# A change to a kernel

A Trainium2 kernel in raw Bass. Each change is traced through the code before it is run; then its result is given, and at the end why.

## The inputs

The reference program's inputs, by name, type and shape:

~~~text
x: float32 [4, 1024, 1024]
ctx_512: float32 [4, 1024, 256]
L0_xattn_W_k: float32 [256, 256]
L0_xattn_b_k: float32 [256]
L0_xattn_ln_gamma: float32 [1024]
L0_xattn_ln_beta: float32 [1024]
L0_ffn_gate_w: float32 [1024, 8]
L0_ffn_w1: float32 [8, 1024, 3584]
L0_ffn_w2: float32 [8, 3584, 1024]
L0_ffn_w3: float32 [8, 1024, 3584]
~~~

## The kernel

This version passes the check below. Parts that the changes do not touch are left out, as marked.

~~~python
import concourse.bass as bass
from concourse import mybir
from contextlib import ExitStack
F32 = mybir.dt.float32
F32R = mybir.dt.float32r
I32 = mybir.dt.int32
U32 = mybir.dt.uint32
ALU = mybir.AluOpType
ACT = mybir.ActivationFunctionType
AX = mybir.AxisListType
P = 128
BATCH, SEQ, D = 4, 1024, 1024
CD = 256
E, M = 8, 3584
T = BATCH * SEQ
KT = D // P
MT = M // P
BANK = 512
UNIT = 4
UNITS = SEQ // (UNIT * P)
BT = SEQ // P
LIST = T
NOROW = T
SB = 3
PADROW = E * LIST
TAB = PADROW + 2 * BT * P
SLOTS = (2 * T // P + E + 2 * E) // SB
META = 32
assert SLOTS < META
LN_EPS, SIM_EPS = 1e-5, 1e-6
SIM_SCALE = 1024 ** -0.5
class Chain:
    def __init__(self, eng, sem, base, per_pass):
        self.eng, self.sem, self.base, self.n, self.per_pass = eng, sem, base, 0, per_pass
    def __call__(self, ins):
        self.n += 1
        ins.then_inc(self.sem, 1)
        self.eng.wait_ge(self.sem, self.base + self.n)
    def close(self):
        assert self.n == self.per_pass, (self.n, self.per_pass)
def attend_and_route(nc, x, ctx_in, W_k, b_k, gamma, beta, gate_w, x1_out, x2_rows, table, meta):
    with ExitStack() as st:
        def sb(name, shape, dt=F32):
            return st.enter_context(nc.sbuf_tensor(name, shape, dt))
        def sem(name):
            return st.enter_context(nc.semaphore(name))
# ... lines 47 to 57 left out
        before = sb("before", [P, P])
# ... lines 59 to 102 left out
        ebase = sb("ebase", [P, E])
# ... lines 104 to 106 left out
        c8 = sb("c8", [P, 12, E])
        i8 = sb("i8", [P, 2, E], I32)
        sidx = sb("sidx", [1, META, E], I32)
        sl = sb("sl", [1, 8, META, E])
        metaf = sb("metaf", [1, 4, META])
        ring = st.enter_context(nc.psum_tensor("ring", [P, 2, BANK], F32))
        simp = st.enter_context(nc.psum_tensor("simp", [P, 2, D], F32))
        rout = st.enter_context(nc.psum_tensor("rout", [P, BANK], F32))
# ... lines 115 to 146 left out
        s_dv = sem("s_dv")
# ... lines 148 to 154 left out
        def _(sp):
            def load_x(tile, u):
                sp.dma_start(xin[:, u, :, :], xr[bass.ds(tile, UNIT)].rearrange("t p d -> p t d")
                             ).then_inc(s_xin[u], 16)
            def load_ctx(b):
                sp.dma_start(ctxt[:, :, :], ctxr[bass.ds(b, 1)].rearrange("b p t c -> p (b t) c")
                             ).then_inc(s_ctx, 16)
            sp.dma_start(wk_in[:, :, :], W_k.rearrange("(a p) c -> p a c", p=P)).then_inc(s_const, 16)
            load_ctx(0)
            load_x(0, 0)
            sp.dma_start(bk_row[:, :], b_k.rearrange("(a n) -> a n", a=1)).then_inc(s_const, 16)
            sp.dma_start(gam[:, :], gamma.partition_broadcast(P)).then_inc(s_const, 16)
            sp.dma_start(bet[:, :], beta.partition_broadcast(P)).then_inc(s_const, 16)
            sp.dma_start(gw[:, :, :], gate_w.rearrange("(k p) e -> p k e", p=P)).then_inc(s_const, 16)
            load_x(UNIT, 1)
            def body(b, last):
                if not last:
                    sp.wait_ge(s_ev, b * RING_B + RING_PRE)
                    load_ctx(b + 1)
                for what, t in BODY[last]:
                    if what == "x1":
                        sp.wait_ge(s_x1, b * BT + t + 1)
                        sp.dma_start(outr[bass.ds(b * BT + t, 1)].rearrange("t p d -> (t p) d"),
                                     x1[:, t % 2, :]).then_inc(s_st[t % 2], 16)
                        if t % UNIT == UNIT - 1 and not last:
                            load_x(b * BT + t - (UNIT - 1) + BT, t // UNIT)
                    elif what == "x2":
                        sp.wait_ge(s_x2, b * BT + t + 1)
                        sp.dma_start(x2r[bass.ds(b * BT + t, 1)].rearrange("t p d -> (t p) d"),
                                     x2[:, t % 2, :]).then_inc(s_st[t % 2], 16)
            with sp.Fori(0, BATCH - 1) as b:
                body(b, False)
            body(BATCH - 1, True)
            for i in range(2):
                sp.wait_ge(s_st[i], BATCH * BT // 2 * 32 + 32)
# ... lines 190 to 244 left out
            def body(b, last):
                step = Chain(pool, s_pq, b * POOL_STEPS + POOL_PRE, POOL_STEPS - (POOL_PRE if last else 0))
                sets = 0
                for what, t in BODY[last]:
                    rstd(step, b, what, t)
                    if what in ("x1", "x2") and sets < 2 * BT:
                        scatter(sets)
                        sets += 1
                assert sets == 2 * BT
                step.close()
                pool.wait_ge(s_rec, b + 1)
                nc.gpsimd.tensor_tensor(rowid[:, :], rowid[:, :], seqs[:, :], ALU.add).then_inc(s_row, 1)
# ... lines 257 to 269 left out
            def turn(n, g0, source):
                pe.wait_ge(s_ev, g0 + n - 1)
                for j, a in enumerate(source):
                    mm = pe.transpose(ring[:, n % 2, j * P:(j + 1) * P], a, ident[:, :])
                mm.then_inc(s_ring, 1)
# ... lines 275 to 340 left out
            def body(b, last):
                n = 0
                for what, t in BODY[last]:
                    n = stage(b, b * RING_B + RING_PRE, n, what, t, AFTER[last])
                pe.wait_ge(s_both, b + 1)
                pe.matmul(rkp[:, :, :], before[:, :], both[:, :, :], start=True, stop=False)
                for q in range(BT):
                    mm = pe.matmul(rkp[:, q + 1:BT + 1, :], onesm[:, :],
                                   both[:, q:q + 1, :].to_broadcast([P, BT - q, E]), start=False, stop=(q == BT - 1))
                mm.then_inc(s_rk, 1)
# ... lines 351 to 365 left out
            def put(g0, n, out, in_):
                act.wait_ge(s_ring, g0 + n + 1)
                nc.scalar.activation(out, in_, ACT.Copy).then_inc(s_ev, 1)
                return n + 1
# ... lines 370 to 398 left out
            def body(b, last):
                n = 0
                for what, t in BODY[last]:
                    n = stage(b, b * RING_B + RING_PRE, n, what, t)
                act.wait_ge(s_lgr, b + 1)
                nc.scalar.activation(pr[:, :, :], lg[:, :, :], ACT.Exp).then_inc(s_pe, 1)
# ... lines 405 to 414 left out
        def _(dve):
            V = nc.vector
# ... lines 417 to 476 left out
            def route(step, b):
                def wide(a):
                    return a.unsqueeze(2).to_broadcast([P, BT, E])
                def pref_b():
                    return preff[:, :].unsqueeze(1).to_broadcast([P, BT, E])
                dve.wait_ge(s_lg, b * BT + BT)
                step(V.tensor_reduce(m1[:, :], lgp, AX.X, ALU.max))
                V.tensor_tensor(lg[:, :, :], lgp, wide(m1[:, :]), ALU.subtract).then_inc(s_lgr, 1)
                dve.wait_ge(s_pe, b + 1)
                step(V.tensor_reduce(msum[:, :], pr[:, :, :], AX.X, ALU.add))
# ... lines 487 to 497 left out
                choose(m2[:, :], oh2[:, :, :])
                V.tensor_tensor(both[:, 0:BT, :], oh1[:, :, :], oh2[:, :, :], ALU.add).then_inc(s_both, 1)
                step(V.tensor_tensor(msum[:, :], m1[:, :], m2[:, :], ALU.add))
                step(V.reciprocal(mk[:, :], msum[:, :]))
# ... lines 502 to 513 left out
            for what, t in PROLOGUE:
                stage(None, 0, what, t, AFTER_PRE.get(("turn1", t - 2)))
            def body(b, last):
                step = Chain(dve, s_dv, b * DV_STEPS, DV_STEPS)
                for what, t in BODY[last]:
                    turned = AFTER[last].get(("turn1", t - 2), 0)
                    stage(step, b, what, t, b * RING_B + RING_PRE + turned)
                route(step, b)
                step.close()
            with dve.Fori(0, BATCH - 1) as b:
                body(b, False)
            body(BATCH - 1, True)
            step = Chain(dve, s_dv, BATCH * DV_STEPS, 38)
            cnt, has, blk, nsl, two, end, beg, th = (c8[:, i, :] for i in range(8))
            tmp, tm2 = c8[:, 8, :], c8[:, 9, :]
            step(V.tensor_tensor(cnt, lbase[:, :], ebase[:, :], ALU.subtract))
            step(V.tensor_scalar(has, cnt, 1.0, None, ALU.min))
# ... lines 531 to 536 left out
            step(V.tensor_scalar(i8[:, 1, :], i8[:, 0, :], 8, None, ALU.logical_shift_right))
            step(V.tensor_copy(nsl, i8[:, 1, :]))
            step(V.scalar_tensor_tensor(out=two, in0=nsl, scalar=3.0, in1=blk, op0=ALU.mult, op1=ALU.subtract))
            step(V.tensor_tensor(th, nsl, two, ALU.subtract))
            step(V.tensor_copy(tmp, nsl))
            step(V.tensor_copy(tm2[:, 0:1], tmp[:, 0:1]))
            step(V.tensor_tensor(tm2[:, 1:E], tmp[:, 1:E], tmp[:, 0:E - 1], ALU.add))
            step(V.tensor_copy(tmp[:, 0:2], tm2[:, 0:2]))
            step(V.tensor_tensor(tmp[:, 2:E], tm2[:, 2:E], tm2[:, 0:E - 2], ALU.add))
            step(V.tensor_copy(end[:, 0:4], tmp[:, 0:4]))
            step(V.tensor_tensor(end[:, 4:E], tmp[:, 4:E], tmp[:, 0:E - 4], ALU.add))
            step(V.tensor_tensor(beg, end, nsl, ALU.subtract))
            def by_slot(a):
                return a[0:1, :].unsqueeze(1).to_broadcast([1, META, E])
            s_i, mine, i_in, over, t_a, t_b = (sl[:, i, :, :] for i in range(6))
            step(V.tensor_copy(s_i, sidx[:, :, :]))
            step(V.tensor_tensor(t_a, s_i, by_slot(beg), ALU.is_ge))
            step(V.tensor_tensor(t_b, s_i, by_slot(end), ALU.is_lt))
            step(V.tensor_tensor(mine, t_a, t_b, ALU.mult))
            step(V.tensor_tensor(i_in, s_i, by_slot(beg), ALU.subtract))
            step(V.tensor_tensor(over, i_in, by_slot(th), ALU.subtract))
            step(V.tensor_scalar(t_a, over, 0.0, float(-P), ALU.max, ALU.mult))
            step(V.scalar_tensor_tensor(out=t_a, in0=i_in, scalar=float(SB * P), in1=t_a, op0=ALU.mult, op1=ALU.add))
            step(V.tensor_tensor(t_a, t_a, by_slot(ebase[:, :]), ALU.add))
            step(V.tensor_tensor(t_a, t_a, mine, ALU.mult))
            step(V.tensor_reduce(metaf[:, 1, :], t_a, AX.X, ALU.add))
            step(V.tensor_scalar(t_b, over, 0.0, None, ALU.is_ge))
            step(V.tensor_scalar(t_b, t_b, -1.0, float(SB), ALU.mult, ALU.add))
            step(V.tensor_tensor(t_b, t_b, mine, ALU.mult))
            step(V.tensor_reduce(metaf[:, 3, :], t_b, AX.X, ALU.add))
            step(V.tensor_tensor(t_a, mine, by_slot(eidf[:, :]), ALU.mult))
            step(V.tensor_reduce(metaf[:, 0, :], t_a, AX.X, ALU.add))
            is3, pl = sl[:, 6, :, 0], sl[:, 7, :, 0]
            V.tensor_scalar(is3, metaf[:, 3, :], float(SB), None, ALU.is_equal)
            step(V.tensor_scalar(pl, metaf[:, 1, :], float(2 * P - PADROW), None, ALU.add))
            V.tensor_tensor(pl, pl, is3, ALU.mult).then_inc(s_dv, 1)
            dve.wait_ge(s_dv, BATCH * DV_STEPS + 39)
            V.tensor_scalar(metaf[:, 2, :], pl, float(PADROW), None, ALU.add).then_inc(s_dv, 1)
            dve.wait_ge(s_dv, BATCH * DV_STEPS + 40)
            V.tensor_copy(meta[:, :, :], metaf[:, :, :]).then_inc(s_dv, 1)
            step.close()
UNIT_STEPS = [("scores", 0, 0), ("exp", 0, 0), ("sim", 0, 2), ("stats", 0, 2), ("x1", 0, 0), ("scores", 0, 1),
              ("exp", 0, 1), ("sim", 0, 3), ("xstats", 1, 0), ("x2", 0, 0), ("turn2", 0, 0), ("norm", 1, 0),
# ... lines 580 to 584 left out
              ("sim", 1, 1), ("stats", 1, 1), ("turn2", 0, 3), ("logits", 0, 3)]
def unit_order(u, last):
    next_batch = u == UNITS - 1
    return [(what, (u + later) * UNIT + r) for what, later, r in UNIT_STEPS
            if not (what in ("ctxT", "kvT", "kv") and not next_batch) and not (later and next_batch and last)]
def ring_after(steps):
    size = {"ctxT": 4, "kvT": 4, "kv": 4, "turn1": 2, "outA": 1, "outB": 1, "turn2": 2}
    n, after = 0, {}
    for step in steps:
        n += size.get(step[0], 0)
        after[step] = n
    return n, after
PROLOGUE = [("ctxT", 0), ("kvT", 0), ("xstats", 0), ("norm", 0), ("norm", 1),
            ("turn1", 0), ("turn1", 1), ("kv", 0), ("norm", 2), ("norm", 3), ("turn1", 2), ("turn1", 3), ("outA", 0), ("outB", 0), ("sim", 0), ("stats", 0), ("sim", 1), ("stats", 1)]
BODY = {last: [step for u in range(UNITS) for step in unit_order(u, last)] for last in (False, True)}
AFTER = {last: ring_after(BODY[last])[1] for last in (False, True)}
RING_PRE, AFTER_PRE = ring_after([("turn2", -1)] + PROLOGUE)
RING_B = ring_after(BODY[False])[0]
POOL_PRE = 3
POOL_STEPS = UNITS + 2 * BT
DV_STEPS = 2 * BT + 1 + 3 + 5 + 1 + 5 + 2 + 2 + 1 + 4 + 1
def experts(nc, w1, w3, w2, out, x2_rows, table, meta):
    STEP4 = MT // 4 - 1
    with ExitStack() as st:
        def sb(name, shape, dt=F32):
            return st.enter_context(nc.sbuf_tensor(name, shape, dt))
        def sem(name):
            return st.enter_context(nc.semaphore(name))
# ... lines 613 to 616 left out
        hi2 = [sb(f"hi2_{i}", [P, D], F32R) for i in range(2)]
        lo2 = [sb(f"lo2_{i}", [P, D], F32R) for i in range(2)]
# ... lines 619 to 623 left out
        hhi = [sb(f"hhi_{i}", [P, SB * P], F32R) for i in range(2)]
        hlo = [sb(f"hlo_{i}", [P, SB * P], F32R) for i in range(2)]
        y = sb("y", [P, SB, D])
        id_g = sb("id_g", [P, SB, 2], I32)
        id_s = sb("id_s", [P, SB, 2], I32)
        ident = sb("ident2", [P, P])
        ticks = sb("ticks", [P, 2])
        p1 = st.enter_context(nc.psum_tensor("p1", [P, BANK], F32))
        p3 = st.enter_context(nc.psum_tensor("p3", [P, BANK], F32))
        acc = st.enter_context(nc.psum_tensor("acc", [P, SB, D], F32))
        s_raw13 = [sem(f"s_raw13_{i}") for i in range(2)]
        s_raw2 = [sem(f"s_raw2_{i}") for i in range(2)]
        s_hi13 = sem("s_hi13")
        s_lo13 = sem("s_lo13")
        s_hi2 = sem("s_hi2")
        s_lo2 = sem("s_lo2")
        s_h1 = sem("s_h1")
        s_h3 = sem("s_h3")
        s_sil = sem("s_sil")
        s_hid = sem("s_hid")
        s_hhi = sem("s_hhi")
        s_hlo = sem("s_hlo")
# ... lines 646 to 649 left out
        s_ya = sem("s_ya")
        s_yd = sem("s_yd")
        s_idg = sem("s_idg")
        s_ids = sem("s_ids")
        s_xg = sem("s_xg")
        s_sc = sem("s_sc")
        s_id = sem("s_id")
        s_tick = sem("s_tick")
        out_rows = out.rearrange("b s d -> (b s) d")
        w1v = w1.rearrange("e (k p) m -> e p k m", p=P)
        w3v = w3.rearrange("e (k p) m -> e p k m", p=P)
        w2v = w2.rearrange("e (m p) d -> e p m d", p=P)
        block = st.enter_context(nc.Block())
        def slot_value(eng, row, s, most):
            return eng.value_load(meta[0:1, row, bass.ds(s, 1)], min_val=0, max_val=most)
        @block.sync
        def _(sp):
            def load(e, pair, parity, s):
                if not (isinstance(pair, int) and pair == 0 and isinstance(s, int)):
                    sp.wait_ge(s_lo13, s * MT + pair * 2 - 2)
                sp.dma_start(raw13[parity][:, 0], w1v[bass.ds(e, 1), :, :, bass.ds(pair * 2 * P, 2 * P)].rearrange(
                    "e p k m -> (e p) k m")).then_inc(s_raw13[parity], 16)
                sp.dma_start(raw13[parity][:, 1], w3v[bass.ds(e, 1), :, :, bass.ds(pair * 2 * P, 2 * P)].rearrange(
                    "e p k m -> (e p) k m")).then_inc(s_raw13[parity], 16)
                if not (isinstance(pair, int) and pair == 0 and isinstance(s, int)):
                    sp.wait_ge(s_lo2, s * MT + pair * 2 - 2)
                sp.dma_start(raw2[parity][:, :, :], w2v[bass.ds(e, 1), :, bass.ds(pair * 2, 2), :].rearrange(
                    "e p m d -> (e p) m d")).then_inc(s_raw2[parity], 16)
            e0 = slot_value(sp, 0, 0, E - 1)
            load(e0, 0, 0, 0)
            with sp.Fori(0, SLOTS) as s:
                nb = slot_value(sp, 3, s, SB)
                with sp.If(nb >= 2):
                    e = slot_value(sp, 0, s, E - 1)
                    with sp.Fori(0, MT // 4 - 1) as i:
                        load(e, i * 2 + 1, 1, s)
                        load(e, i * 2 + 2, 0, s)
                    load(e, MT // 2 - 1, 1, s)
                nxt = slot_value(sp, 3, s + 1, SB)
                with sp.If(nxt >= 2):
                    e = slot_value(sp, 0, s + 1, E - 1)
                    load(e, 0, 0, s + 1)
        @block.scalar
        def _(act):
            def split13(s, fills, par4):
                j, half = par4 // 2, par4 % 2
                act.wait_ge(s_raw13[j], (s * (MT // 4) + fills) * 32)
                nc.scalar.activation(hi13[par4 % 2][:, :, :, :].rearrange("p a k c -> p (a k) c"),
                                     raw13[j][:, :, :, half * P:(half + 1) * P].rearrange("p a k c -> p (a k) c"),
                                     ACT.Copy).then_inc(s_hi13, 1)
            def tile(s, base, q, quad, last):
                g = s * MT + base
                if not last:
                    act.wait_ge(s_h3, g + q)
                    split13(s, quad + (1 if q == 3 else 0), (q + 1) % 4)
                act.wait_ge(s_h1, g + q + 1)
                act.wait_ge(s_hid, g + q)
                nc.scalar.activation(sil[:, :], p1[:, 0:SB * P], ACT.Silu).then_inc(s_sil, 1)
                act.wait_ge(s_raw2[q // 2], (s * (MT // 4) + quad) * 16)
                nc.scalar.activation(hi2[q % 2][:, :], raw2[q // 2][:, q % 2, :], ACT.Copy).then_inc(s_hi2, 1)
                act.wait_ge(s_hid, g + q + 1)
                nc.scalar.activation(hhi[q % 2][:, :], hid[:, :], ACT.Copy).then_inc(s_hhi, 1)
            def rows_split(n):
                for q in range(2 * SB):
                    blk, k = q // 2, 4 * (q % 2)
                    act.wait_ge(s_t, n * (2 * SB) + q + 1)
                    nc.scalar.activation(xhi[:, k:k + 4, blk * P:(blk + 1) * P],
                                         (p1, p3)[q % 2][:, :].rearrange("p (k i) -> p k i", k=4),
                                         ACT.Copy).then_inc(s_thi, 1)
            rows_split(0)
            split13(0, 1, 0)
            with act.Fori(0, SLOTS) as s:
                nb = slot_value(act, 3, s, SB)
                nxt = slot_value(act, 3, s + 1, SB)
                with act.If(nb >= 2):
                    with act.Fori(0, STEP4) as i:
                        for q in range(4):
                            tile(s, i * 4, q, i + 1, False)
                    for q in range(4):
                        tile(s, STEP4 * 4, q, STEP4 + 1, q == 3)
                    rows_split(s + 1)
                with act.If(nxt >= 2):
                    split13(s + 1, 1, 0)
                with act.If(nb >= 2):
                    act.wait_ge(s_ids, s * 32 + 32)
                    act.wait_ge(s_out, s + 1)
                    act.wait_ge(s_sc, s * (SB * 16))
                    for j in range(SB):
                        last = nc.scalar.activation(y[:, j, 0:BANK], acc[:, j, 0:BANK], ACT.Copy,
                                                    scale=id_s[:, j, 1:2].bitcast(F32))
                    last.then_inc(s_ya, 1)
        @block.vector
        def _(dve):
            V = nc.vector
            def split13(s, m, par4):
                j, half = par4 // 2, par4 % 2
                g = s * MT + m
                dve.wait_ge(s_hi13, g + 1)
                V.tensor_tensor(lo13[par4 % 2][:, :, :, :].rearrange("p a k c -> p (a k) c"),
                                raw13[j][:, :, :, half * P:(half + 1) * P].rearrange("p a k c -> p (a k) c"),
                                hi13[par4 % 2][:, :, :, :].rearrange("p a k c -> p (a k) c").bitcast(F32),
                                ALU.subtract).then_inc(s_lo13, 1)
            def tile(s, base, q, last):
                g = s * MT + base
                if not last:
                    split13(s, base + (q + 1), (q + 1) % 4)
                dve.wait_ge(s_h3, g + q + 1)
                dve.wait_ge(s_sil, g + q + 1)
                dve.wait_ge(s_hlo, g + q)
                V.tensor_tensor(hid[:, :], sil[:, :], p3[:, 0:SB * P], ALU.mult).then_inc(s_hid, 1)
                dve.wait_ge(s_hi2, g + q + 1)
                V.tensor_tensor(lo2[q % 2][:, :], raw2[q // 2][:, q % 2, :], hi2[q % 2][:, :].bitcast(F32),
                                ALU.subtract).then_inc(s_lo2, 1)
                dve.wait_ge(s_hhi, g + q + 1)
                V.tensor_tensor(hlo[q % 2][:, :], hid[:, :], hhi[q % 2][:, :].bitcast(F32),
                                ALU.subtract).then_inc(s_hlo, 1)
            def rows_split(n):
                for q in range(2 * SB):
                    blk, k = q // 2, 4 * (q % 2)
                    dve.wait_ge(s_thi, n * (2 * SB) + q + 1)
                    V.tensor_tensor(xlo[:, k:k + 4, blk * P:(blk + 1) * P],
                                    (p1, p3)[q % 2][:, :].rearrange("p (k i) -> p k i", k=4),
                                    xhi[:, k:k + 4, blk * P:(blk + 1) * P].bitcast(F32),
                                    ALU.subtract).then_inc(s_tlo, 1)
            rows_split(0)
            split13(0, 0, 0)
            with dve.Fori(0, SLOTS) as s:
                nb = slot_value(dve, 3, s, SB)
                nxt = slot_value(dve, 3, s + 1, SB)
                with dve.If(nb >= 2):
                    with dve.Fori(0, STEP4) as i:
                        for q in range(4):
                            tile(s, i * 4, q, False)
                    for q in range(4):
                        tile(s, STEP4 * 4, q, q == 3)
                    rows_split(s + 1)
                with dve.If(nxt >= 2):
                    split13(s + 1, 0, 0)
                with dve.If(nb >= 2):
                    dve.wait_ge(s_ids, s * 32 + 32)
                    dve.wait_ge(s_out, s + 1)
                    dve.wait_ge(s_sc, s * (SB * 16))
                    for j in range(SB):
                        last = V.tensor_scalar(y[:, j, BANK:D], acc[:, j, BANK:D], id_s[:, j, 1:2].bitcast(F32), None,
                                               ALU.mult)
                    last.then_inc(s_yd, 1)
        @block.tensor
        def _(pe):
            def hidden(s, m, par, nb, after_rows):
                g = s * MT + m
                n = nb * P
                pe.wait_ge(s_lo13, g + 1)
                if after_rows:
                    pe.wait_ge(s_tlo, s * (2 * SB) + 2 * SB)
                else:
                    pe.wait_ge(s_sil, g)
                for a, (bank, done) in enumerate(((p1, s_h1), (p3, s_h3))):
                    if a == 1 and not after_rows:
                        pe.wait_ge(s_hid, g)
                    for k in range(KT):
                        pe.matmul(bank[:, 0:n], hi13[par][:, a, k, :], xhi[:, k, 0:n], start=(k == 0), stop=False)
                        pe.matmul(bank[:, 0:n], hi13[par][:, a, k, :], xlo[:, k, 0:n], start=False, stop=False)
                        mm = pe.matmul(bank[:, 0:n], lo13[par][:, a, k, :], xhi[:, k, 0:n], start=False,
                                       stop=(k == KT - 1))
                    mm.then_inc(done, 1)
            def down(s, m, par, nb, first, last, blocks=None):
                g = s * MT + m
                pe.wait_ge(s_hlo, g + 1)
                pe.wait_ge(s_lo2, g + 1)
                for j in blocks if blocks is not None else range(nb):
                    for h in range(2):
                        o = acc[:, j, h * BANK:(h + 1) * BANK]
                        rows, cols = slice(j * P, (j + 1) * P), slice(h * BANK, (h + 1) * BANK)
                        pe.matmul(o, hhi[par][:, rows], hi2[par][:, cols], start=first, stop=False)
                        pe.matmul(o, hhi[par][:, rows], lo2[par][:, cols], start=False, stop=False)
                        mm = pe.matmul(o, hlo[par][:, rows], hi2[par][:, cols], start=False, stop=last)
                return mm
            def turn(n, q, first=False):
                blk, k = q // 2, 4 * (q % 2)
                if q == 0:
                    pe.wait_ge(s_xg, n * (SB * 16) + SB * 16)
                if q >= 2:
                    pe.wait_ge(s_tlo, n * (2 * SB) + q - 1)
                elif not first:
                    pe.wait_ge((s_sil, s_hid)[q], n * MT)
                for j in range(4):
                    mm = pe.transpose((p1, p3)[q % 2][:, j * P:(j + 1) * P], xg[:, blk, (k + j) * P:(k + j + 1) * P],
                                      ident[:, :])
                mm.then_inc(s_t, 1)
            def slot(s, nb):
                hidden(s, 0, 0, nb, True)
                hidden(s, 1, 1, nb, False)
                pe.wait_ge(s_ya, s)
                pe.wait_ge(s_yd, s)
                down(s, 0, 0, nb, True, False)
                with pe.Fori(0, MT // 2 - 1) as i:
                    for j in range(2):
                        hidden(s, i * 2 + (2 + j), j, nb, False)
                        down(s, i * 2 + (1 + j), 1 - j, nb, False, False)
                turn(s + 1, 0)
                turn(s + 1, 1)
                down(s, MT - 1, 1, nb, False, True, [0])
                turn(s + 1, 2)
                turn(s + 1, 3)
                mm = down(s, MT - 1, 1, nb, False, True, range(1, nb))
                mm.then_inc(s_out, 1)
                turn(s + 1, 4)
                turn(s + 1, 5)
            pe.wait_ge(s_id, 2)
            for h in range(2):
                for c in range(4):
                    pe.transpose(acc[:, SB - 1, h * BANK + c * P:h * BANK + (c + 1) * P], ident[:, :], ident[:, :])
            for q in range(2 * SB):
                turn(0, q, first=True)
            with pe.Fori(0, SLOTS) as s:
                nb = slot_value(pe, 3, s, SB)
                with pe.If(nb == 3):
                    slot(s, 3)
                with pe.If(nb == 2):
                    slot(s, 2)
        @block.gpsimd
        def _(pool):
            pool.memset(ident[:, :], 1.0).then_inc(s_id, 1)
            pool.wait_ge(s_id, 1)
            nc.gpsimd.affine_select(out=ident[:, :], in_=ident[:, :], compare_op=ALU.is_equal, fill=0.0,
                                    base=0, pattern=[[1, P]], channel_multiplier=-1).then_inc(s_id, 1)
            def records(s, to, done):
                place = slot_value(pool, 1, s, E * LIST)
                third = slot_value(pool, 2, s, E * LIST)
                pool.dma_start(to[:, 0:2, :], table[bass.ds(place, 2 * P), :].rearrange("(j p) c -> p j c", p=P)
                               ).then_inc(done, 16)
                pool.dma_start(to[:, 2, :], table[bass.ds(third, P), :]).then_inc(done, 16)
            def tick(n):
                pool.wait_ge(s_tick, n + 1)
                nc.gpsimd.tensor_tensor(ticks[:, 0:1], ticks[:, 0:1], ticks[:, 1:2], ALU.add).then_inc(s_tick, 1)
            def gather(n, ticked):
                records(n, id_g, s_idg)
                pool.wait_ge(s_idg, n * 32 + 32)
                tick(ticked)
                for j in range(SB):
                    pool.indirect_dma_start(out=xg[:, j, :], out_offset=None, in_=x2_rows,
                                            in_offset=bass.IndirectOffsetOnAxis(ap=id_g[:, j, 0:1], axis=0)
                                            ).then_inc(s_xg, 16)
            nc.gpsimd.memset(ticks[:, :], 0.0).then_inc(s_tick, 1)
            gather(0, 0)
            with pool.Fori(0, SLOTS) as s:
                nb = slot_value(pool, 3, s, SB)
                with pool.If(nb >= 2):
                    pool.wait_ge(s_t, s * (2 * SB) + 2 * SB)
                    pool.wait_ge(s_xg, s * (SB * 16) + SB * 16)
                    gather(s + 1, s * 2 + 1)
                    records(s, id_s, s_ids)
                    pool.wait_ge(s_ids, s * 32 + 32)
                    pool.wait_ge(s_ya, s + 1)
                    pool.wait_ge(s_yd, s + 1)
                    tick(s * 2 + 2)
                    for j in range(SB):
                        pool.indirect_dma_start(
                            out=out_rows, out_offset=bass.IndirectOffsetOnAxis(ap=id_s[:, j, 0:1], axis=0),
                            in_=y[:, j, :], in_offset=None, compute_op=ALU.add, bounds_check=T - 1,
                            oob_is_err=False).then_inc(s_sc, 16)
                    pool.wait_ge(s_sc, s * (SB * 16) + SB * 16)
def moe_kernel(nc, x, ctx_in, W_k, b_k, gamma, beta, gate_w, w1, w2, w3, out):
    x2_rows = nc.dram_tensor("x2_rows", [T + 1, D], F32, kind="Internal").ap()
    table = nc.dram_tensor("table", [TAB, 2], I32, kind="Internal").ap()
    with nc.sbuf_tensor("meta", [1, 4, META], I32) as meta:
        attend_and_route(nc, x, ctx_in, W_k, b_k, gamma, beta, gate_w, out, x2_rows, table, meta)
        experts(nc, w1, w3, w2, out, x2_rows, table, meta)
_INS = ['x', 'ctx_512', 'L0_xattn_W_k', 'L0_xattn_b_k', 'L0_xattn_ln_gamma', 'L0_xattn_ln_beta', 'L0_ffn_gate_w',
        'L0_ffn_w1', 'L0_ffn_w2', 'L0_ffn_w3']
def kernel(**inputs):
# ... lines 921 to 925 left out
    for name in _INS:
        a = _np.ascontiguousarray(inputs[name])
        arrays[f"in_{name}"] = a
        args.append(nc.dram_tensor(f"in_{name}", a.shape, mybir.dt.from_np(a.dtype), kind="ExternalInput").ap())
    args.append(nc.dram_tensor("out_x", (BATCH, SEQ, D), F32, kind="ExternalOutput").ap())
# ... lines 931 to 934 left out
~~~

## The check

Each version is built for the chip and then run in the instruction-level simulator with its race detector on. The run must end, and the outputs must be finite and agree with the reference within bounds. A version can fail by a data race, a semaphore race, a deadlock, NaN or inf, wrong values, a read of memory that it has not written, or a refusal by the build. The simulator fills memory that was never written with NaN and refuses most reads of bytes that still belong to an earlier tile. The race detector takes semaphore waits and drains, with what follows from them, as order. Queue order serves between TensorE's matmuls and transposes, except in the row-tile case below; on another engine it does not order a compute instruction's write after an earlier compute instruction's read, whatever the distance. It also counts as data races, when nothing orders them, two engines on one PSUM bank and 32-partition quadrant, reads included; two matmuls from different row tiles of one tiling mode into one bank and quadrant; and two Pool instructions in which different Q7 cores both read or both write the same 16 partitions, the cores being counted from each operand's start partition. A wait on an engine's compute instruction covers its earlier compute instructions. Most reads of SBUF or PSUM bytes last written under another tensor's name are refused, padding included.

## Change 1, to the kernel above

~~~diff
--- before.py
+++ after.py
@@ -26,6 +26,9 @@
 TAB = PADROW + 2 * BT * P
 SLOTS = (2 * T // P + E + 2 * E) // SB
 META = 32
+META_STEPS = 45
+GROUP = 32
+WIDTHS = range(2 * P // GROUP, SB * P // GROUP + 1)
 assert SLOTS < META
 LN_EPS, SIM_EPS = 1e-5, 1e-6
 SIM_SCALE = 1024 ** -0.5
@@ -108,6 +111,7 @@
         i8 = sb("i8", [P, 2, E], I32)
         sidx = sb("sidx", [1, META, E], I32)
         sl = sb("sl", [1, 8, META, E])
+        im = sb("im", [1, 2, META], I32)
         metaf = sb("metaf", [1, 4, META])
         ring = st.enter_context(nc.psum_tensor("ring", [P, 2, BANK], F32))
         simp = st.enter_context(nc.psum_tensor("simp", [P, 2, D], F32))
@@ -523,8 +527,8 @@
             with dve.Fori(0, BATCH - 1) as b:
                 body(b, False)
             body(BATCH - 1, True)
-            step = Chain(dve, s_dv, BATCH * DV_STEPS, 38)
-            cnt, has, blk, nsl, two, end, beg, th = (c8[:, i, :] for i in range(8))
+            step = Chain(dve, s_dv, BATCH * DV_STEPS, META_STEPS)
+            cnt, has, blk, nsl, two, end, beg = (c8[:, i, :] for i in range(7))
             tmp, tm2 = c8[:, 8, :], c8[:, 9, :]
             step(V.tensor_tensor(cnt, lbase[:, :], ebase[:, :], ALU.subtract))
             step(V.tensor_scalar(has, cnt, 1.0, None, ALU.min))
@@ -537,10 +541,8 @@
             step(V.tensor_scalar(i8[:, 1, :], i8[:, 0, :], 8, None, ALU.logical_shift_right))
             step(V.tensor_copy(nsl, i8[:, 1, :]))
             step(V.scalar_tensor_tensor(out=two, in0=nsl, scalar=3.0, in1=blk, op0=ALU.mult, op1=ALU.subtract))
-            step(V.tensor_tensor(th, nsl, two, ALU.subtract))
-            step(V.tensor_copy(tmp, nsl))
-            step(V.tensor_copy(tm2[:, 0:1], tmp[:, 0:1]))
-            step(V.tensor_tensor(tm2[:, 1:E], tmp[:, 1:E], tmp[:, 0:E - 1], ALU.add))
+            step(V.tensor_copy(tm2[:, 0:1], nsl[:, 0:1]))
+            step(V.tensor_tensor(tm2[:, 1:E], nsl[:, 1:E], nsl[:, 0:E - 1], ALU.add))
             step(V.tensor_copy(tmp[:, 0:2], tm2[:, 0:2]))
             step(V.tensor_tensor(tmp[:, 2:E], tm2[:, 2:E], tm2[:, 0:E - 2], ALU.add))
             step(V.tensor_copy(end[:, 0:4], tmp[:, 0:4]))
@@ -548,32 +550,38 @@
             step(V.tensor_tensor(beg, end, nsl, ALU.subtract))
             def by_slot(a):
                 return a[0:1, :].unsqueeze(1).to_broadcast([1, META, E])
-            s_i, mine, i_in, over, t_a, t_b = (sl[:, i, :, :] for i in range(6))
+            s_i, mine, i_in, start, t_a, t_b = (sl[:, i, :, :] for i in range(6))
             step(V.tensor_copy(s_i, sidx[:, :, :]))
             step(V.tensor_tensor(t_a, s_i, by_slot(beg), ALU.is_ge))
             step(V.tensor_tensor(t_b, s_i, by_slot(end), ALU.is_lt))
             step(V.tensor_tensor(mine, t_a, t_b, ALU.mult))
             step(V.tensor_tensor(i_in, s_i, by_slot(beg), ALU.subtract))
-            step(V.tensor_tensor(over, i_in, by_slot(th), ALU.subtract))
-            step(V.tensor_scalar(t_a, over, 0.0, float(-P), ALU.max, ALU.mult))
-            step(V.scalar_tensor_tensor(out=t_a, in0=i_in, scalar=float(SB * P), in1=t_a, op0=ALU.mult, op1=ALU.add))
-            step(V.tensor_tensor(t_a, t_a, by_slot(ebase[:, :]), ALU.add))
+            step(V.tensor_tensor(t_a, i_in, by_slot(two), ALU.min))
+            step(V.scalar_tensor_tensor(out=start, in0=i_in, scalar=float(SB), in1=t_a, op0=ALU.mult,
+                                        op1=ALU.subtract))
+            step(V.scalar_tensor_tensor(out=t_a, in0=start, scalar=float(P), in1=by_slot(ebase[:, :]), op0=ALU.mult,
+                                        op1=ALU.add))
             step(V.tensor_tensor(t_a, t_a, mine, ALU.mult))
             step(V.tensor_reduce(metaf[:, 1, :], t_a, AX.X, ALU.add))
-            step(V.tensor_scalar(t_b, over, 0.0, None, ALU.is_ge))
-            step(V.tensor_scalar(t_b, t_b, -1.0, float(SB), ALU.mult, ALU.add))
-            step(V.tensor_tensor(t_b, t_b, mine, ALU.mult))
-            step(V.tensor_reduce(metaf[:, 3, :], t_b, AX.X, ALU.add))
+            step(V.scalar_tensor_tensor(out=t_a, in0=start, scalar=float(-P), in1=by_slot(cnt), op0=ALU.mult,
+                                        op1=ALU.add))
+            step(V.tensor_scalar(t_a, t_a, float(2 * P), None, ALU.max))
+            step(V.tensor_tensor(t_b, i_in, by_slot(two), ALU.is_lt))
+            step(V.tensor_scalar(t_b, t_b, float(-P), float(SB * P), ALU.mult, ALU.add))
+            step(V.tensor_tensor(t_a, t_a, t_b, ALU.min))
+            step(V.tensor_tensor(t_a, t_a, mine, ALU.mult))
+            step(V.tensor_reduce(metaf[:, 0, :], t_a, AX.X, ALU.add))
+            step(V.tensor_scalar(im[:, 0, :], metaf[:, 0, :], float(GROUP - 1), None, ALU.add))
+            step(V.tensor_scalar(im[:, 1, :], im[:, 0, :], 5, None, ALU.logical_shift_right))
+            step(V.tensor_copy(metaf[:, 3, :], im[:, 1, :]))
             step(V.tensor_tensor(t_a, mine, by_slot(eidf[:, :]), ALU.mult))
             step(V.tensor_reduce(metaf[:, 0, :], t_a, AX.X, ALU.add))
             is3, pl = sl[:, 6, :, 0], sl[:, 7, :, 0]
-            V.tensor_scalar(is3, metaf[:, 3, :], float(SB), None, ALU.is_equal)
+            step(V.tensor_scalar(is3, metaf[:, 3, :], float(2 * P // GROUP), None, ALU.is_gt))
             step(V.tensor_scalar(pl, metaf[:, 1, :], float(2 * P - PADROW), None, ALU.add))
-            V.tensor_tensor(pl, pl, is3, ALU.mult).then_inc(s_dv, 1)
-            dve.wait_ge(s_dv, BATCH * DV_STEPS + 39)
-            V.tensor_scalar(metaf[:, 2, :], pl, float(PADROW), None, ALU.add).then_inc(s_dv, 1)
-            dve.wait_ge(s_dv, BATCH * DV_STEPS + 40)
-            V.tensor_copy(meta[:, :, :], metaf[:, :, :]).then_inc(s_dv, 1)
+            step(V.tensor_tensor(pl, pl, is3, ALU.mult))
+            step(V.tensor_scalar(metaf[:, 2, :], pl, float(PADROW), None, ALU.add))
+            step(V.tensor_copy(meta[:, :, :], metaf[:, :, :]))
             step.close()
 UNIT_STEPS = [("scores", 0, 0), ("exp", 0, 0), ("sim", 0, 2), ("stats", 0, 2), ("x1", 0, 0), ("scores", 0, 1),
               ("exp", 0, 1), ("sim", 0, 3), ("xstats", 1, 0), ("x2", 0, 0), ("turn2", 0, 0), ("norm", 1, 0),
@@ -604,7 +612,6 @@
 POOL_STEPS = UNITS + 2 * BT
 DV_STEPS = 2 * BT + 1 + 3 + 5 + 1 + 5 + 2 + 2 + 1 + 4 + 1
 def experts(nc, w1, w3, w2, out, x2_rows, table, meta):
-    STEP4 = MT // 4 - 1
     with ExitStack() as st:
         def sb(name, shape, dt=F32):
             return st.enter_context(nc.sbuf_tensor(name, shape, dt))
@@ -628,6 +635,7 @@
         id_s = sb("id_s", [P, SB, 2], I32)
         ident = sb("ident2", [P, P])
         ticks = sb("ticks", [P, 2])
+        free_at_start = sb("free_at_start", [P, 8])
         p1 = st.enter_context(nc.psum_tensor("p1", [P, BANK], F32))
         p3 = st.enter_context(nc.psum_tensor("p3", [P, BANK], F32))
         acc = st.enter_context(nc.psum_tensor("acc", [P, SB, D], F32))
@@ -653,6 +661,7 @@
         s_ids = sem("s_ids")
         s_xg = sem("s_xg")
         s_sc = sem("s_sc")
+        s_added = sem("s_added")
         s_id = sem("s_id")
         s_tick = sem("s_tick")
         out_rows = out.rearrange("b s d -> (b s) d")
@@ -666,27 +675,24 @@
         def _(sp):
             def load(e, pair, parity, s):
                 if not (isinstance(pair, int) and pair == 0 and isinstance(s, int)):
-                    sp.wait_ge(s_lo13, s * MT + pair * 2 - 2)
+                    sp.wait_ge(s_lo13, s * MT + pair * 2 - 1)
                 sp.dma_start(raw13[parity][:, 0], w1v[bass.ds(e, 1), :, :, bass.ds(pair * 2 * P, 2 * P)].rearrange(
                     "e p k m -> (e p) k m")).then_inc(s_raw13[parity], 16)
                 sp.dma_start(raw13[parity][:, 1], w3v[bass.ds(e, 1), :, :, bass.ds(pair * 2 * P, 2 * P)].rearrange(
                     "e p k m -> (e p) k m")).then_inc(s_raw13[parity], 16)
                 if not (isinstance(pair, int) and pair == 0 and isinstance(s, int)):
-                    sp.wait_ge(s_lo2, s * MT + pair * 2 - 2)
+                    sp.wait_ge(s_lo2, s * MT + pair * 2 - 1)
                 sp.dma_start(raw2[parity][:, :, :], w2v[bass.ds(e, 1), :, bass.ds(pair * 2, 2), :].rearrange(
                     "e p m d -> (e p) m d")).then_inc(s_raw2[parity], 16)
             e0 = slot_value(sp, 0, 0, E - 1)
             load(e0, 0, 0, 0)
             with sp.Fori(0, SLOTS) as s:
-                nb = slot_value(sp, 3, s, SB)
-                with sp.If(nb >= 2):
+                with sp.If(slot_value(sp, 3, s, WIDTHS[-1]) > 0):
                     e = slot_value(sp, 0, s, E - 1)
                     with sp.Fori(0, MT // 4 - 1) as i:
                         load(e, i * 2 + 1, 1, s)
                         load(e, i * 2 + 2, 0, s)
                     load(e, MT // 2 - 1, 1, s)
-                nxt = slot_value(sp, 3, s + 1, SB)
-                with sp.If(nxt >= 2):
                     e = slot_value(sp, 0, s + 1, E - 1)
                     load(e, 0, 0, s + 1)
         @block.scalar
@@ -697,17 +703,16 @@
                 nc.scalar.activation(hi13[par4 % 2][:, :, :, :].rearrange("p a k c -> p (a k) c"),
                                      raw13[j][:, :, :, half * P:(half + 1) * P].rearrange("p a k c -> p (a k) c"),
                                      ACT.Copy).then_inc(s_hi13, 1)
-            def tile(s, base, q, quad, last):
+            def tile(s, base, q, quad):
                 g = s * MT + base
-                if not last:
-                    act.wait_ge(s_h3, g + q)
-                    split13(s, quad + (1 if q == 3 else 0), (q + 1) % 4)
+                act.wait_ge(s_h3, g + q + 1)
+                split13(s, quad + (1 if q == 3 else 0), (q + 1) % 4)
                 act.wait_ge(s_h1, g + q + 1)
-                act.wait_ge(s_hid, g + q)
+                act.wait_ge(s_hid, g + q + 1)
                 nc.scalar.activation(sil[:, :], p1[:, 0:SB * P], ACT.Silu).then_inc(s_sil, 1)
                 act.wait_ge(s_raw2[q // 2], (s * (MT // 4) + quad) * 16)
                 nc.scalar.activation(hi2[q % 2][:, :], raw2[q // 2][:, q % 2, :], ACT.Copy).then_inc(s_hi2, 1)
-                act.wait_ge(s_hid, g + q + 1)
+                act.wait_ge(s_hid, g + q + 2)
                 nc.scalar.activation(hhi[q % 2][:, :], hid[:, :], ACT.Copy).then_inc(s_hhi, 1)
             def rows_split(n):
                 for q in range(2 * SB):
@@ -719,21 +724,14 @@
             rows_split(0)
             split13(0, 1, 0)
             with act.Fori(0, SLOTS) as s:
-                nb = slot_value(act, 3, s, SB)
-                nxt = slot_value(act, 3, s + 1, SB)
-                with act.If(nb >= 2):
-                    with act.Fori(0, STEP4) as i:
+                with act.If(slot_value(act, 3, s, WIDTHS[-1]) > 0):
+                    with act.Fori(0, MT // 4) as i:
                         for q in range(4):
-                            tile(s, i * 4, q, i + 1, False)
-                    for q in range(4):
-                        tile(s, STEP4 * 4, q, STEP4 + 1, q == 3)
+                            tile(s, i * 4, q, i + 1)
                     rows_split(s + 1)
-                with act.If(nxt >= 2):
-                    split13(s + 1, 1, 0)
-                with act.If(nb >= 2):
                     act.wait_ge(s_ids, s * 32 + 32)
                     act.wait_ge(s_out, s + 1)
-                    act.wait_ge(s_sc, s * (SB * 16))
+                    act.wait_ge(s_added, s + 1)
                     for j in range(SB):
                         last = nc.scalar.activation(y[:, j, 0:BANK], acc[:, j, 0:BANK], ACT.Copy,
                                                     scale=id_s[:, j, 1:2].bitcast(F32))
@@ -749,13 +747,12 @@
                                 raw13[j][:, :, :, half * P:(half + 1) * P].rearrange("p a k c -> p (a k) c"),
                                 hi13[par4 % 2][:, :, :, :].rearrange("p a k c -> p (a k) c").bitcast(F32),
                                 ALU.subtract).then_inc(s_lo13, 1)
-            def tile(s, base, q, last):
+            def tile(s, base, q):
                 g = s * MT + base
-                if not last:
-                    split13(s, base + (q + 1), (q + 1) % 4)
-                dve.wait_ge(s_h3, g + q + 1)
+                split13(s, base + (q + 1), (q + 1) % 4)
+                dve.wait_ge(s_h3, g + q + 2)
                 dve.wait_ge(s_sil, g + q + 1)
-                dve.wait_ge(s_hlo, g + q)
+                dve.wait_ge(s_hlo, g + q + 1)
                 V.tensor_tensor(hid[:, :], sil[:, :], p3[:, 0:SB * P], ALU.mult).then_inc(s_hid, 1)
                 dve.wait_ge(s_hi2, g + q + 1)
                 V.tensor_tensor(lo2[q % 2][:, :], raw2[q // 2][:, q % 2, :], hi2[q % 2][:, :].bitcast(F32),
@@ -771,59 +768,55 @@
                                     (p1, p3)[q % 2][:, :].rearrange("p (k i) -> p k i", k=4),
                                     xhi[:, k:k + 4, blk * P:(blk + 1) * P].bitcast(F32),
                                     ALU.subtract).then_inc(s_tlo, 1)
+            for i, free in enumerate((s_lo13, s_lo2, s_hid, s_hlo, s_yd, s_ya, s_h3)):
+                V.memset(free_at_start[:, i:i + 1], 0.0).then_inc(free, 1)
             rows_split(0)
             split13(0, 0, 0)
             with dve.Fori(0, SLOTS) as s:
-                nb = slot_value(dve, 3, s, SB)
-                nxt = slot_value(dve, 3, s + 1, SB)
-                with dve.If(nb >= 2):
-                    with dve.Fori(0, STEP4) as i:
+                with dve.If(slot_value(dve, 3, s, WIDTHS[-1]) > 0):
+                    with dve.Fori(0, MT // 4) as i:
                         for q in range(4):
-                            tile(s, i * 4, q, False)
-                    for q in range(4):
-                        tile(s, STEP4 * 4, q, q == 3)
+                            tile(s, i * 4, q)
                     rows_split(s + 1)
-                with dve.If(nxt >= 2):
-                    split13(s + 1, 0, 0)
-                with dve.If(nb >= 2):
                     dve.wait_ge(s_ids, s * 32 + 32)
                     dve.wait_ge(s_out, s + 1)
-                    dve.wait_ge(s_sc, s * (SB * 16))
+                    dve.wait_ge(s_added, s + 1)
                     for j in range(SB):
                         last = V.tensor_scalar(y[:, j, BANK:D], acc[:, j, BANK:D], id_s[:, j, 1:2].bitcast(F32), None,
                                                ALU.mult)
                     last.then_inc(s_yd, 1)
         @block.tensor
         def _(pe):
-            def hidden(s, m, par, nb, after_rows):
+            def hidden(s, m, par, n, after_rows):
                 g = s * MT + m
-                n = nb * P
-                pe.wait_ge(s_lo13, g + 1)
+                pe.wait_ge(s_lo13, g + 2)
                 if after_rows:
                     pe.wait_ge(s_tlo, s * (2 * SB) + 2 * SB)
                 else:
                     pe.wait_ge(s_sil, g)
                 for a, (bank, done) in enumerate(((p1, s_h1), (p3, s_h3))):
                     if a == 1 and not after_rows:
-                        pe.wait_ge(s_hid, g)
+                        pe.wait_ge(s_hid, g + 1)
                     for k in range(KT):
                         pe.matmul(bank[:, 0:n], hi13[par][:, a, k, :], xhi[:, k, 0:n], start=(k == 0), stop=False)
                         pe.matmul(bank[:, 0:n], hi13[par][:, a, k, :], xlo[:, k, 0:n], start=False, stop=False)
                         mm = pe.matmul(bank[:, 0:n], lo13[par][:, a, k, :], xhi[:, k, 0:n], start=False,
                                        stop=(k == KT - 1))
                     mm.then_inc(done, 1)
-            def down(s, m, par, nb, first, last, blocks=None):
-                g = s * MT + m
-                pe.wait_ge(s_hlo, g + 1)
-                pe.wait_ge(s_lo2, g + 1)
-                for j in blocks if blocks is not None else range(nb):
+            def down_part(par, j, h, first, last):
+                o = acc[:, j, h * BANK:(h + 1) * BANK]
+                rows, cols = slice(j * P, (j + 1) * P), slice(h * BANK, (h + 1) * BANK)
+                pe.matmul(o, hhi[par][:, rows], hi2[par][:, cols], start=first, stop=False)
+                pe.matmul(o, hhi[par][:, rows], lo2[par][:, cols], start=False, stop=False)
+                return pe.matmul(o, hlo[par][:, rows], hi2[par][:, cols], start=False, stop=last)
+            def down_ready(s, m):
+                pe.wait_ge(s_hlo, s * MT + m + 2)
+                pe.wait_ge(s_lo2, s * MT + m + 2)
+            def down(s, m, par, nb, first):
+                down_ready(s, m)
+                for j in range(nb):
                     for h in range(2):
-                        o = acc[:, j, h * BANK:(h + 1) * BANK]
-                        rows, cols = slice(j * P, (j + 1) * P), slice(h * BANK, (h + 1) * BANK)
-                        pe.matmul(o, hhi[par][:, rows], hi2[par][:, cols], start=first, stop=False)
-                        pe.matmul(o, hhi[par][:, rows], lo2[par][:, cols], start=False, stop=False)
-                        mm = pe.matmul(o, hlo[par][:, rows], hi2[par][:, cols], start=False, stop=last)
-                return mm
+                        down_part(par, j, h, first, False)
             def turn(n, q, first=False):
                 blk, k = q // 2, 4 * (q % 2)
                 if q == 0:
@@ -831,30 +824,35 @@
                 if q >= 2:
                     pe.wait_ge(s_tlo, n * (2 * SB) + q - 1)
                 elif not first:
-                    pe.wait_ge((s_sil, s_hid)[q], n * MT)
+                    pe.wait_ge((s_sil, s_hid)[q], n * MT + q)
                 for j in range(4):
                     mm = pe.transpose((p1, p3)[q % 2][:, j * P:(j + 1) * P], xg[:, blk, (k + j) * P:(k + j + 1) * P],
                                       ident[:, :])
                 mm.then_inc(s_t, 1)
-            def slot(s, nb):
-                hidden(s, 0, 0, nb, True)
-                hidden(s, 1, 1, nb, False)
-                pe.wait_ge(s_ya, s)
-                pe.wait_ge(s_yd, s)
-                down(s, 0, 0, nb, True, False)
-                with pe.Fori(0, MT // 2 - 1) as i:
+            def slot(s, n):
+                nb = -(-n // P)
+                hidden(s, 0, 0, n, True)
+                hidden(s, 1, 1, n, False)
+                pe.wait_ge(s_ya, s + 1)
+                pe.wait_ge(s_yd, s + 1)
+                down(s, 0, 0, nb, True)
+                with pe.Fori(0, MT // 2 - 2) as i:
                     for j in range(2):
-                        hidden(s, i * 2 + (2 + j), j, nb, False)
-                        down(s, i * 2 + (1 + j), 1 - j, nb, False, False)
-                turn(s + 1, 0)
-                turn(s + 1, 1)
-                down(s, MT - 1, 1, nb, False, True, [0])
-                turn(s + 1, 2)
-                turn(s + 1, 3)
-                mm = down(s, MT - 1, 1, nb, False, True, range(1, nb))
+                        hidden(s, i * 2 + (2 + j), j, n, False)
+                        down(s, i * 2 + (1 + j), 1 - j, nb, False)
+                hidden(s, MT - 2, 0, n, False)
+                down(s, MT - 3, 1, nb, False)
+                hidden(s, MT - 1, 1, n, False)
+                parts = [(par, j, h) for par in range(2) for j in range(nb) for h in range(2)]
+                turns = {SB: (2, 3, 5, 6, 8, 9), 2: (2, 3, 4, 5, 6, 7)}[nb]
+                for at, (par, j, h) in enumerate(parts):
+                    for q in range(2 * SB):
+                        if turns[q] == at:
+                            turn(s + 1, q)
+                    if j == 0 and h == 0:
+                        down_ready(s, MT - 2 + par)
+                    mm = down_part(par, j, h, False, par == 1)
                 mm.then_inc(s_out, 1)
-                turn(s + 1, 4)
-                turn(s + 1, 5)
             pe.wait_ge(s_id, 2)
             for h in range(2):
                 for c in range(4):
@@ -862,11 +860,10 @@
             for q in range(2 * SB):
                 turn(0, q, first=True)
             with pe.Fori(0, SLOTS) as s:
-                nb = slot_value(pe, 3, s, SB)
-                with pe.If(nb == 3):
-                    slot(s, 3)
-                with pe.If(nb == 2):
-                    slot(s, 2)
+                width = slot_value(pe, 3, s, WIDTHS[-1])
+                for w in WIDTHS[::-1]:
+                    with pe.If(width == w):
+                        slot(s, w * GROUP)
         @block.gpsimd
         def _(pool):
             pool.memset(ident[:, :], 1.0).then_inc(s_id, 1)
@@ -890,18 +887,18 @@
                     pool.indirect_dma_start(out=xg[:, j, :], out_offset=None, in_=x2_rows,
                                             in_offset=bass.IndirectOffsetOnAxis(ap=id_g[:, j, 0:1], axis=0)
                                             ).then_inc(s_xg, 16)
+            nc.gpsimd.memset(free_at_start[:, 7:8], 0.0).then_inc(s_added, 1)
             nc.gpsimd.memset(ticks[:, :], 0.0).then_inc(s_tick, 1)
             gather(0, 0)
             with pool.Fori(0, SLOTS) as s:
-                nb = slot_value(pool, 3, s, SB)
-                with pool.If(nb >= 2):
+                with pool.If(slot_value(pool, 3, s, WIDTHS[-1]) > 0):
                     pool.wait_ge(s_t, s * (2 * SB) + 2 * SB)
                     pool.wait_ge(s_xg, s * (SB * 16) + SB * 16)
                     gather(s + 1, s * 2 + 1)
                     records(s, id_s, s_ids)
                     pool.wait_ge(s_ids, s * 32 + 32)
-                    pool.wait_ge(s_ya, s + 1)
-                    pool.wait_ge(s_yd, s + 1)
+                    pool.wait_ge(s_ya, s + 2)
+                    pool.wait_ge(s_yd, s + 2)
                     tick(s * 2 + 2)
                     for j in range(SB):
                         pool.indirect_dma_start(
@@ -909,6 +906,8 @@
                             in_=y[:, j, :], in_offset=None, compute_op=ALU.add, bounds_check=T - 1,
                             oob_is_err=False).then_inc(s_sc, 16)
                     pool.wait_ge(s_sc, s * (SB * 16) + SB * 16)
+                    pool.wait_ge(s_added, s + 1)
+                    nc.gpsimd.memset(free_at_start[:, 7:8], 0.0).then_inc(s_added, 1)
 def moe_kernel(nc, x, ctx_in, W_k, b_k, gamma, beta, gate_w, w1, w2, w3, out):
     x2_rows = nc.dram_tensor("x2_rows", [T + 1, D], F32, kind="Internal").ap()
     table = nc.dram_tensor("table", [TAB, 2], I32, kind="Internal").ap()
~~~

### Trace

1. Hunks in order.
   - Constants `META_STEPS`, `GROUP`, `WIDTHS` (8..12), and new SBUF `im`.
   - DVE table code: slot order, new `start`, width in row 3, 45 chained steps.
   - `free_at_start`, `s_added`.
   - sp load waits go from -2 to -1, and the load for the next slot becomes unconditional.
   - ACT and DVE `tile` always split one tile ahead; several waits go up by 1.
   - DVE: seven memsets increment `s_lo13, s_lo2, s_hid, s_hlo, s_yd, s_ya, s_h3`.
   - PE: `n` columns instead of `nb*P`, reordered tail with `turns`, five `If(width == w)` bodies.
   - Pool: `s_ya`/`s_yd` at s+2, and `s_added` memsets.

2. Does `step.close()` assert? The passing code had 38 chained steps.
   - Scan: `th` and the `tmp` copy are gone, -2.
   - `over`, `t_a`, stt, ebase (4) become min, `start`, stt (3), -1.
   - The old width part of 4 becomes stt, max, is_lt, scalar, min, mult, reduce, +31, shift, copy (10), +6.
   - `is3` +1; the last three instructions +3.
   - 38-2-1+6+1+3 = 45. The assert holds.

3. Table values. `two` slots now come first: `start = 3*i - min(i, two)`. For blk=5, nsl=2 and two=1: slot 0 starts at 0 with 2 blocks, slot 1 starts at 2 with 3 blocks. For blk=4, two=2: starts 0 and 2. For blk=3, two=0: one slot of 3.
   The row count is min(max(cnt - 128*start, 256), 256 or 384). The last slot of blk=5, cnt=520 has 520-256=264, so (264+31)>>5 = 9. An inactive slot gives 31>>5 = 0. Active values lie in 8..12, so exactly one `If` matches. `is3` is width > 8; the third block starts at place+256, otherwise PADROW = 32768 = the bound. `metaf[:, 0, :]` is copied into `im` before it is reused for the expert. The lines that form `blk` are left out.

4. Hazards in that code. Every instruction is a step with a wait, so each read follows its write. `tm2[:, 1:E]` reads `nsl`, another buffer; `tmp` is filled in both halves before `end` reads it. `cnt` (c8 row 0) and `two` (row 4) are not overwritten in the printed lines. `im[:, 0, :]` is written before the shift, and the shift uses int32 as the existing `i8` shift does. By_slot operands are SBUF patterns of the same rank as the existing ones. Nothing fails.

5. Do the initial increments create a semaphore race? `s_ya` gets +1 from DVE and later ones from ACT. ACT's first comes after `act.wait_ge(s_out, 1)`, PE's s_out follows `pe.wait_ge(s_ya, 1)`, and that wait needs DVE's increment. The order is fixed. `s_h3` gets +1 from DVE; PE's first increment follows `pe.wait_ge(s_lo13, 2)`, met by a DVE split queued after all memsets, and a wait covers earlier ones of that engine. ACT's `s_h3 >= 1` can only be met first by the memset. The others are DVE only, and `s_added` is Pool only. The memsets write distinct columns; Pool rewrites column 7 only after `pool.wait_ge(s_added, s + 1)`. Closed.

6. Counts with the offset. For tile m, ACT waits `s_h3 >= m+1`, that is m real increments, so hidden(m-1) is done and `hi13[(m+1)%2]` is free; DVE's `lo13` follows through `s_hi13`. `s_hid >= m+1` before `sil`, `m+2` before `hhi`; DVE `s_h3 >= m+2`; hidden `s_lo13 >= m+2`, `s_hid >= m+1`; `s_sil` and `s_h1` got no initial increment and keep their values. down_ready uses m+2. Pool waits s+2 and PE s+1 on `s_ya`/`s_yd`. All agree.

7. Raw loads. Pair 2 of slot 0 waits 3, so two real lo13: pair 0 consumed. The next slot's pair 0 waits 28(s+1)-1, so 26 real increments in the slot: m=24, 25, the last readers of parity 0. Same for `s_lo2`. Tile 27 on ACT waits `s_raw13[0]` at (7s+8)*32; loads of parity 0 are 1 + 7s + 6 + 1 = 7s+8. DVE split of m=28 waits hi13 28s+29, and ACT makes 1+28(s+1). In a cyclic sense, lo13 of m=25 is made in tile 24, so the load's wait on `s_lo13` is met before tile 27. No hang.

8. After the last active slot an unused load and split happen, with expert 0 from an inactive entry. s+1 is at most 29 < META. No one reads those bytes later, and the load's own waits are met, so the run still ends.

9. PE tail. The loop has 12 trips: hidden 2..25, down 1..24; then hidden 26, down 25, hidden 27, parts of down 26 and 27. Every pair is present. For width 12 there are 12 parts with turns at 2,3,5,6,8,9; for nb=2, 8 parts with turns at 2..7. All six turns are issued. `hi2[1]` for tile 27 is written after `s_h1` of hidden 27, which follows down 25 on PE. The next slot's `hi2[0]` waits its hidden 0, after all parts.

10. Can the turns hang? turn 0 waits `s_sil >= 28(s+1)`, turn 1 `s_hid >= 28(s+1)+1`; both come from tile 27, which needs no PE work after hidden 27. turn 2 waits xlo of turn 0, which needs ACT and DVE to leave tile 27: hhi and hlo need no down part. `s_xg` comes from Pool after `s_t >= 6s+6`, reached in the previous slot, and Pool finishes slot s-1 once ACT and DVE evacuate after `s_out`, independently of this tail. No cycle. xhi is overwritten only after `s_t`, after hidden 27 on PE.

11. Partial width. With n=288, `p1` columns 288..383 are read by ACT and `p3`'s by DVE. Who wrote them? turns 4 and 5 fill 512 columns of each bank under those names, before the slot. Per the Trainium skill's PSUM page, `start` clears bits and not data, so the values stay finite. They reach only hidden columns above n, hence acc rows whose records lie beyond cnt. The padding records' initialisation is left out; by `NOROW = T` and `bounds_check=T - 1` they would be dropped. `acc` block 2 in a narrow slot holds earlier data, the first from the ident transposes.

12. y reuse. ACT and DVE wait `s_added >= s+1`: the initial one, then one per slot after `pool.wait_ge(s_sc, 48s+48)`. The scatter that read `y` is complete. id_s is reloaded only after that wait as well.

13. Growth is 256 bytes for `im` and 32 for `free_at_start`; the totals cannot be formed. PSUM stays at 1+1+6 = 8 banks.

14. The riskiest new access is ACT and DVE reading the columns above n, closed by the full-bank turns; next is the early split, closed by `act.wait_ge(s_h3, g + q + 1)`. No fault was found, so a pass is forecast, with residual risk in left-out lines.

Verdict before the run: it passes the check (chance of passing: 88 in 100).

### Result

The version failed with a semaphore race.

~~~text
SemaphoreRace: The program ends on core 0 but no engine of the core is ordered after these semaphore increments. Wait for each on core 0 before the program ends (a plain Pool drain also waits for Pool's own DMAs):
  semaphore $136 s_raw2_0: SP (I-2966) (incremented it to 2704)
~~~

## Trying a fix

The message says that SP raised `s_raw2_0` to 2704 and that nothing is ordered after it. 2704 is 169 * 16. Each active slot issues seven parity 0 loads, including `load(e, 0, 0, s + 1)`, after the first load of all: 7 * 24 + 1 = 169 for 24 active slots. The change dropped `with sp.If(nxt >= 2):`, so slot 23 also prefetches. ACT's split in tile 27 still waits for that `raw13` load, at `(7s+8)*32`, but the `raw2` load would be awaited only by the next slot's tile 0, which never runs; 168 * 16 is the last count awaited. Step 8 asked only whether the bytes are read. A repair can wait for the last count. ACT at the slot's end suits, because its next tile 0 waits for the same value.

~~~diff
--- before.py
+++ after.py
@@ -737,4 +737,5 @@
                                                     scale=id_s[:, j, 1:2].bitcast(F32))
                     last.then_inc(s_ya, 1)
+                    act.wait_ge(s_raw2[0], (s * (MT // 4) + MT // 4 + 1) * 16)
         @block.vector
         def _(dve):
~~~

For s = 23 the wait asks for (161 + 7 + 1) * 16 = 2704, so ACT is ordered after the named increment. It cannot hang: the load waits only for `s_lo2`, supplied by DVE before the slot's end. Later parity 0 loads need `lo2` made from ACT's next `hi2`, hence follow the wait. The last `s_lo13` precedes `s_yd`, which Pool awaits. The remaining risk is a wrong value compared only after the run. Chance of passing: 88 in 100.

The patched version passed the check.

The run confirms that the added wait cures the fault and the check found no second one behind it; the patched version was not run on a chip. ACT's next `split13` now also follows this load; a wait in SP's `If` body, which was not run, should serve too. "The load waits only for `s_lo2`" is false: SP first passes `sp.wait_ge(s_lo13, ...)`. "Step 8 asked only" omits "the load's own waits are met".

## Why change 1 failed

The rule comes from the message: a DMA's semaphore increment must have some engine of the core ordered after it before the program ends. Before the change the `nxt` guard protected these lines, since it never issued a load without a consumer.

No output reads the extra `raw2` bytes. Whether a DMA landing after the end would harm a chip or a following kernel was not run.

The trace in hindsight. Step 8 reached the place and closed it wrongly: "No one reads those bytes later, and the load's own waits are met, so the run still ends." It checked what the load waits for, and not who waits for the load. That nobody reads the bytes was the warning sign, since it means no consumer's wait covers the completion.

Step 7 counted `s_raw13[0]` against ACT's waits, 7s+8 on both sides, and for the second tensor checked only `s_lo2`, with "Same for `s_lo2`". The same count for `s_raw2[0]` gives 7s+8 loads by the end of slot s but a highest wait of (7s+7)*16, since `tile` splits `raw13` one tile ahead and reads `raw2` for the current tile. The printed lines showed this without knowing how many slots are active. In the patched version ACT's highest wait on `s_raw2[0]` in slot s is (7s+8)*16.

To carry over. When a guarded prefetch is made unconditional, take each of its DMAs separately and compare the final increment of its semaphore with the largest value that any engine has waited for by the program's end, the waits of the last trip included. A prefetch that nobody consumes still needs some engine ordered after its completion before the program ends: by a wait or, for Pool's own DMAs, by a plain Pool drain, as the message says.
